# A change to a kernel

A Trainium2 kernel in Tile. Each change is traced through the code before it is run; then its result is given, and at the end why.

## The inputs

From the reference program:

~~~python
kernel_name = 'mk_gps_d2_gnn_r32_340c74'
~~~

The reference program's inputs, by name, type and shape:

~~~text
x: float32 [3125, 256]
src: int32 [50000]
dst: int32 [50000]
edge_attr_2: float32 [50000, 2]
edge_weight: float32 [50000]
L0_gnn_weight: float32 [256, 256]
L0_gnn_bias: float32 [256]
L0_mix_t: float32 [4]
L0_mix_w_qkv: float32 [256, 384]
L0_mix_mem_kv: float32 [2, 4, 32, 4]
L0_mix_w_out: float32 [128, 256]
L0_mix_b_out: float32 [256]
L0_mix_g_out: float32 [256]
L0_mix_g_pre: float32 [256]
L0_ffn_Wr: float32 [256, 8]
L0_ffn_W1s: float32 [256, 1024]
L0_ffn_b1s: float32 [1024]
L0_ffn_W2s: float32 [1024, 256]
L0_ffn_b2s: float32 [256]
L0_ffn_W1p: float32 [8, 256, 1024]
L0_ffn_b1p: float32 [8, 1024]
L0_ffn_W2p: float32 [8, 1024, 256]
L0_ffn_b2p: float32 [8, 256]
L1_gnn_W_forward: float32 [64, 256]
L1_gnn_W_reverse: float32 [64, 256]
L1_gnn_attn_forward: float32 [1, 4, 64]
L1_mix_Wqkv: float32 [1536, 256]
L1_mix_Wout: float32 [256, 512]
L1_mix_bout: float32 [256]
L1_ffn_W_gat: float32 [256, 16]
L1_ffn_att_src: float32 [4, 4]
L1_ffn_att_dst: float32 [4, 4]
L1_ffn_b_gat: float32 [16]
L1_ffn_ln_gamma: float32 [16]
L1_ffn_ln_beta: float32 [16]
L1_ffn_W1: float32 [4, 256, 512]
L1_ffn_b1: float32 [4, 512]
L1_ffn_W2: float32 [4, 512, 256]
L1_ffn_b2: float32 [4, 256]
L1_ffn_edge_index: int32 [2, 32768]
~~~

## The kernel

This version passes the check below. Parts that the changes do not touch are left out, as marked.

~~~python
from contextlib import ExitStack
import concourse.bass as bass
import concourse.tile as tile
from concourse import mybir
from concourse.masks import make_identity
from concourse._compat import with_exitstack
F32 = mybir.dt.float32
I32 = mybir.dt.int32
AF = mybir.ActivationFunctionType
OP = mybir.AluOpType
AX = mybir.AxisListType
PSUM = bass.MemoryType.PSUM
DRAM = bass.MemoryType.DRAM
N = 3125
D = 256
P = 125
NT = 25
CHUNKS = ((0, 4), (4, 4), (8, 4), (12, 4), (16, 3), (19, 3), (22, 3))
E = 50000
NJ = 391
LAST = E - 127 * NJ
GROUP = 8
TABLES = 4
LN_EPS = 1e-5
BIG = 1e30
def gather(nc, out, table, idx):
    nc.gpsimd.indirect_dma_start(
        out=out, out_offset=None, in_=table,
        in_offset=bass.IndirectOffsetOnAxis(ap=idx, axis=0))
def scatter(nc, table, idx, rows, add=False):
    kw = {"compute_op": OP.add} if add else {}
    nc.gpsimd.indirect_dma_start(
        out=table, out_offset=bass.IndirectOffsetOnAxis(ap=idx, axis=0),
        in_=rows, in_offset=None, **kw)
def row_bcast(ap, parts):
    return bass.AP(tensor=ap.tensor, offset=ap.offset, ap=[[0, parts], [1, ap.size()]])
def rows_of(table):
    return table.rearrange("(p t) d -> p t d", p=P)
class Kernel:
    def __init__(self, ctx, tc, a, out):
        self.tc, self.nc, self.a, self.out = tc, tc.nc, a, out
        self.const = ctx.enter_context(tc.tile_pool(name="const", bufs=1))
        self.dram = ctx.enter_context(tc.tile_pool(name="dram", bufs=1, space=DRAM))
    def constants(self):
        nc, a, c = self.nc, self.a, self.const
        self.x = c.tile([P, NT, D], F32, name="x")
        for t0, n in CHUNKS:
            nc.sync.dma_start(self.x[:, t0:t0 + n, :], rows_of(a["x"])[:, t0:t0 + n, :])
        self.ident = c.tile([128, 128], F32, name="ident")
        make_identity(nc, self.ident)
        self.below = c.tile([128, 128], F32, name="below")
# ... lines 52 to 54 left out
        self.spare = c.tile([128, 1], F32, name="spare")
        nc.gpsimd.iota(self.spare, pattern=[[0, 1]], base=N, channel_multiplier=1,
                       allow_small_or_imprecise_dtypes=True)
        self.eps = c.tile([128, 1], F32, name="eps")
        nc.vector.memset(self.eps, LN_EPS)
        self.ones = c.tile([128, 1], F32, name="ones")
# ... lines 61 to 63 left out
        self.cols = c.tile([128, total], F32, name="cols")
        self.col_at = {}
        with self.tc.tile_pool(name="c_s", bufs=1) as sp, \
                self.tc.tile_pool(name="c_p", bufs=1, space=PSUM) as pp:
            st = sp.tile([total, 128], F32, name="c_st")
# ... lines 69 to 75 left out
            pt = pp.tile([128, total], F32, name="c_pt")
            nc.tensor.transpose(pt, st, self.ident[:total, :total])
            nc.vector.tensor_copy(self.cols, pt)
    def col(self, name, i):
        j = self.col_at[name] + i
        return self.cols[:, j:j + 1]
    def bcast(self, pool, name, parts=P):
        v = self.a[name]
        t = pool.tile([parts, v.size()], F32, name="b_" + name)
        self.nc.sync.dma_start(t, row_bcast(v, parts))
        return t
    def layernorm(self, pool, psum, tag, xT, xn=None):
        nc = self.nc
        st = pool.tile([P, NT, 6], F32, name="ln_st" + tag)
        mv = pool.tile([P, NT, 2], F32, name="ln_mv" + tag)
        rs = pool.tile([P, NT], F32, name="ln_rs" + tag)
        for t0, n in CHUNKS:
# ... lines 93 to 97 left out
            nc.vector.reciprocal(rs[:, s], rs[:, s])
            if xn is not None:
                row = xn[:, s, :]
            else:
                row = pool.tile([P, 4, D], F32, name="ln_row" + tag, bufs=2)
            for i in range(n):
                t = t0 + i
                nc.vector.tensor_scalar(row[:, i, :], self.x[:, t, :], mv[:, t, 0:1], rs[:, t:t + 1],
                                        op0=OP.subtract, op1=OP.mult)
            for k in range(2):
                pt = psum.tile([128, 4, P], F32, name="ln_pt")
                for i in range(n):
                    nc.tensor.transpose(pt[:, i, :], row[:, i, k * 128:(k + 1) * 128],
                                        self.ident[:P, :P])
                nc.scalar.copy(xT[:, k, t0 * P:(t0 + n) * P],
                               pt[:, :n, :].rearrange("p a b -> p (a b)"))
    def token_matmul(self, out, xT, t, w):
        for k in range(2):
            self.nc.tensor.matmul(out, xT[:, k, t * P:(t + 1) * P], w[:, k, :],
                                  start=(k == 0), stop=(k == 1))
    def edge_column(self, pool, ap, dtype, name, width=1):
        nc = self.nc
        t = pool.tile([128, NJ, width], dtype, name=name)
        nc.vector.memset(t, 0)
        head = bass.AP(tensor=ap.tensor, offset=ap.offset, ap=[[NJ * width, 127], [1, NJ * width]])
        tail = bass.AP(tensor=ap.tensor, offset=ap.offset + 127 * NJ * width,
                       ap=[[LAST * width, 1], [1, LAST * width]])
        nc.sync.dma_start(t[:127].rearrange("p j w -> p (j w)"), head)
        nc.sync.dma_start(t[127:128, :LAST, :].rearrange("p j w -> p (j w)"), tail)
        return t if width > 1 else t.rearrange("p j w -> p (j w)")
    def same_target(self, pool, psum, idx_f, j0, n, weight, want_target):
        nc = self.nc
        S = pool.tile([128, GROUP, 128], F32, name="S", bufs=3)
        if want_target:
            cnt = pool.tile([128, GROUP], F32, name="cnt", bufs=2)
        for i0 in range(0, n, 4):
            m = min(4, n - i0)
            pt = psum.tile([128, 4, 128], F32, name="ptgt")
            for i in range(m):
                j = j0 + i0 + i
                nc.tensor.transpose(pt[:, i, :], idx_f[:, j:j + 1].to_broadcast([128, 128]), self.ident)
            for i in range(m):
                j = j0 + i0 + i
                one = idx_f[:, j:j + 1]
                if weight is None:
                    nc.vector.tensor_scalar(S[:, i0 + i, :], pt[:, i, :], one, None, op0=OP.is_equal)
                else:
                    nc.vector.tensor_scalar(S[:, i0 + i, :], pt[:, i, :], one, weight[:, j:j + 1],
                                            op0=OP.is_equal, op1=OP.mult)
                if want_target:
                    junk = pool.tile([128, 128], F32, name="junk", bufs=2)
                    nc.vector.scalar_tensor_tensor(junk, pt[:, i, :], one, self.below,
                                                   op0=OP.is_equal, op1=OP.mult,
                                                   accum_out=cnt[:, i0 + i:i0 + i + 1])
        if not want_target:
            return S, None
        nc.vector.tensor_scalar(cnt[:, :n], cnt[:, :n], 1.0, None, op0=OP.min)
        off = pool.tile([128, GROUP], F32, name="off", bufs=2)
        nc.vector.scalar_tensor_tensor(off[:, :n], idx_f[:, j0:j0 + n], self.spare, cnt[:, :n],
                                       op0=OP.subtract, op1=OP.mult)
        target = pool.tile([128, GROUP], I32, name="target", bufs=3)
        nc.vector.tensor_sub(target[:, :n], idx_f[:, j0:j0 + n], off[:, :n])
        return S, target
    def layer0_mix(self):
        nc, tc, a = self.nc, self.tc, self.a
        with ExitStack() as c:
            big = c.enter_context(tc.tile_pool(name="l0", bufs=1))
            ed = c.enter_context(tc.tile_pool(name="l0e", bufs=1))
            ps_t = c.enter_context(tc.tile_pool(name="l0pt", bufs=2, space=PSUM))
            ps_m = c.enter_context(tc.tile_pool(name="l0pm", bufs=2, space=PSUM))
            ps_a = c.enter_context(tc.tile_pool(name="l0pa", bufs=2, space=PSUM))
            ps_c = c.enter_context(tc.tile_pool(name="l0pc", bufs=1, space=PSUM))
            wg = big.tile([128, 2, D], F32, name="wg")
            nc.sync.dma_start(wg, a["L0_gnn_weight"].rearrange("(k p) m -> p k m", p=128))
            src = self.edge_column(ed, a["src"], I32, "e_src")
            dst = self.edge_column(ed, a["dst"], I32, "e_dst")
            wgt = self.edge_column(ed, a["edge_weight"], F32, "e_w")
            wqkv = big.tile([128, 2, 384], F32, name="wqkv")
            nc.sync.dma_start(wqkv, a["L0_mix_w_qkv"].rearrange("(k p) m -> p k m", p=128))
            wout = big.tile([128, D], F32, name="wout")
            nc.sync.dma_start(wout, a["L0_mix_w_out"])
            mem = big.tile([128, 2, 4], F32, name="mem")
# ... lines 180 to 184 left out
            ymix = big.tile([P, NT, D], F32, name="ymix")
            nc.vector.memset(ymix, 0.0)
            zrow = big.tile([128, D], F32, name="zrow")
            nc.vector.memset(zrow, 0.0)
            tabs = []
            for k in range(TABLES):
                tab = self.dram.tile([N + 128, D], F32, name=f"acc0_{k}")
                nc.sync.dma_start(rows_of(tab[:N]), ymix)
                nc.sync.dma_start(tab[N:], zrow)
                tabs.append(tab)
            xn = big.tile([P, NT, D], F32, name="xn")
            xT = big.tile([128, 2, N], F32, name="xT0")
            self.layernorm(big, ps_a, "0", xT, xn)
            sup = self.dram.tile([N, D], F32, name="support")
            for t0, n in CHUNKS:
                st = ed.tile([P, 4, D], F32, name="sup_st", bufs=2)
                for i in range(n):
                    pm = ps_a.tile([P, D], F32, name="ln_pt")
                    self.token_matmul(pm, xT, t0 + i, wg)
                    nc.scalar.copy(st[:, i, :], pm)
                nc.sync.dma_start(rows_of(sup)[:, t0:t0 + n, :], st[:, :n, :])
            src_f = ed.tile([128, NJ], F32, name="e_srcf")
            nc.vector.tensor_copy(src_f, src)
            def edges(j0):
                n = min(GROUP, NJ - j0)
                S, target = self.same_target(ed, ps_t, src_f, j0, n, wgt, True)
                for i in range(n):
                    j = j0 + i
                    g = ed.tile([128, D], F32, name="msg", bufs=6)
                    gather(nc, g, sup[:], dst[:, j:j + 1])
                    pm = ps_m.tile([128, D], F32, name="pmsg")
                    nc.tensor.matmul(pm, S[:, i, :], g, start=True, stop=True)
                    v = ed.tile([128, D], F32, name="summed", bufs=6)
                    nc.scalar.copy(v, pm)
                    scatter(nc, tabs[j % TABLES][:], target[:, i:i + 1], v, add=True)
            for j0 in range(0, NJ, GROUP):
                edges(j0)
            for k in range(2):
                nc.vector.tensor_scalar(wqkv[:, k, :], wqkv[:, k, :], self.col("L0_mix_g_pre", k), None,
                                        op0=OP.mult)
            rn = self.inverse_norm(big, ed, xn, "a")
            qkv = big.tile([P, NT, 384], F32, name="qkv")
            for t in range(NT):
                pm = ps_a.tile([P, 384], F32, name="ln_pt")
# ... lines 229 to 231 left out
            kmx = big.tile([P, 128], F32, name="kmx")
            nc.vector.tensor_reduce(kmx, k_.rearrange("p t d -> p d t"), AX.X, OP.max)
            pt = ps_a.tile([128, P], F32, name="ln_pt")
            nc.tensor.transpose(pt, kmx, self.ident[:P, :P])
            kcol = big.tile([128, 2], F32, name="kcol")
            nc.vector.tensor_reduce(kcol[:, 0:1], pt, AX.X, OP.max)
            nc.vector.tensor_reduce(kcol[:, 1:2], mem[:, 0, :], AX.X, OP.max)
            kmax = big.tile([128, 2], F32, name="kmax")
            nc.vector.tensor_tensor(kmax[:, 0:1], kcol[:, 0:1], kcol[:, 1:2], OP.max)
            nc.vector.tensor_scalar(kmax[:, 1:2], kmax[:, 0:1], -1.0, None, op0=OP.mult)
            pt = ps_a.tile([P, 128], F32, name="ln_pt")
            nc.tensor.transpose(pt, kmax[:, 0:1].to_broadcast([128, P]), self.ident)
            kb = big.tile([P, 128], F32, name="kb")
            nc.vector.tensor_copy(kb, pt)
            nc.vector.tensor_sub(k_, k_, kb[:, None, :].to_broadcast([P, NT, 128]))
            nc.scalar.activation(k_, k_, AF.Exp)
            kv_mem = big.tile([128, 2, 4], F32, name="kv_mem")
            nc.scalar.activation(kv_mem[:, 0, :], mem[:, 0, :], AF.Exp, bias=kmax[:, 1:2])
            nc.vector.tensor_copy(kv_mem[:, 1, :], mem[:, 1, :])
            memT = big.tile([4, 2, 128], F32, name="memT")
            for i in range(2):
                pt = ps_a.tile([4, 128], F32, name="ln_pt")
                nc.tensor.transpose(pt, kv_mem[:, i, :], self.ident)
                nc.vector.tensor_copy(memT[:, i, :], pt)
            qh = q.rearrange("p t (h d) -> p t h d", h=4)
            qs = big.tile([P, NT, 4], F32, name="qs")
# ... lines 258 to 260 left out
            qz = big.tile([P, NT, 4], F32, name="qz")
# ... lines 262 to 264 left out
            pc = ps_c.tile([128, 128], F32, name="pctx")
            pd = ps_c.tile([128, 1], F32, name="pden")
            for t in range(NT):
                nc.tensor.matmul(pc, v_[:, t, :], k_[:, t, :], start=(t == 0), stop=False)
                nc.tensor.matmul(pd, k_[:, t, :], self.ones[:P], start=(t == 0), stop=False)
            nc.tensor.matmul(pc, memT[:, 1, :], memT[:, 0, :], start=False, stop=True)
            nc.tensor.matmul(pd, memT[:, 0, :], self.ones[:4], start=False, stop=True)
            ctxT = big.tile([128, 128], F32, name="ctxT")
            nc.vector.memset(ctxT, 0.0)
# ... lines 274 to 276 left out
            den = big.tile([128, 1], F32, name="den")
            nc.vector.reciprocal(den, pd)
            pm = ps_a.tile([128, D], F32, name="ln_pt")
            nc.tensor.matmul(pm, ctxT, wout, start=True, stop=True)
            cw = big.tile([128, D], F32, name="cw")
            nc.vector.tensor_scalar(cw, pm, den, 32.0 ** -0.5, op0=OP.mult, op1=OP.mult)
            for t0, n in CHUNKS:
                pt = ps_a.tile([128, 4, P], F32, name="ln_pt")
                for i in range(n):
                    nc.tensor.transpose(pt[:, i, :], q[:, t0 + i, :], self.ident[:P, :P])
                qT = ed.tile([128, 4, P], F32, name="qT", bufs=2)
                nc.scalar.copy(qT[:, :n, :], pt[:, :n, :])
                for i in range(n):
                    pm = ps_a.tile([P, D], F32, name="ln_pt")
# ... lines 291 to 299 left out
            for t0, n in CHUNKS:
                s = slice(t0, t0 + n)
                for tab in tabs:
                    r = ed.tile([P, 4, D], F32, name="sup_st", bufs=2)
                    nc.sync.dma_start(r[:, :n, :], rows_of(tab[:N])[:, s, :])
                    nc.vector.tensor_add(self.x[:, s, :], self.x[:, s, :], r[:, :n, :])
    def inverse_norm(self, pool, work, x, tag):
        nc = self.nc
        r = pool.tile([P, NT], F32, name="rn" + tag)
        for t in range(NT):
            sq = work.tile([P, D], F32, name="sq", bufs=2)
            nc.scalar.activation(sq, x[:, t, :], AF.Square, accum_out=r[:, t:t + 1])
        nc.scalar.activation(r, r, AF.Sqrt)
        nc.vector.tensor_scalar(r, r, 1e-12, None, op0=OP.max)
        nc.vector.reciprocal(r, r)
        nc.vector.tensor_scalar(r, r, float(D) ** 0.5, None, op0=OP.mult)
        return r
    def top_two(self, pool, v, ne, tag):
        nc = self.nc
        tie = pool.tile([P, ne, ne], F32, name="tie" + tag)
# ... lines 320 to 322 left out
        mask = pool.tile([P, NT, ne], F32, name="mask" + tag)
        rank = pool.tile([P, NT, ne], F32, name="rank" + tag)
        for t0 in range(0, NT, 5):
            s = slice(t0, t0 + 5)
            shape = [P, 5, ne, ne]
            gt = pool.tile(shape, F32, name="gt" + tag)
            eq = pool.tile(shape, F32, name="eq" + tag)
# ... lines 330 to 338 left out
    def softmax_parts(self, pool, v, ne, tag):
        nc = self.nc
        mx = pool.tile([P, NT], F32, name="sm_mx" + tag)
        nc.vector.tensor_reduce(mx, v, AX.X, OP.max)
        ex = pool.tile([P, NT, ne], F32, name="sm_ex" + tag)
        nc.vector.tensor_sub(ex, v, mx[:, :, None].to_broadcast([P, NT, ne]))
        nc.scalar.activation(ex, ex, AF.Exp)
        return ex
    def normalise(self, pool, v, ne, tag):
        nc = self.nc
        z = pool.tile([P, NT], F32, name="nz" + tag)
        nc.vector.tensor_reduce(z, v, AX.X, OP.add)
        nc.vector.reciprocal(z, z)
        nc.vector.tensor_mul(v, v, z[:, :, None].to_broadcast([P, NT, ne]))
    def layer0_ffn(self):
        nc, tc, a = self.nc, self.tc, self.a
        NE, FC = 8, 8
        with ExitStack() as c:
            big = c.enter_context(tc.tile_pool(name="f0", bufs=1))
            wp = c.enter_context(tc.tile_pool(name="f0w", bufs=2))
            hp = c.enter_context(tc.tile_pool(name="f0h", bufs=2))
            ps_a = c.enter_context(tc.tile_pool(name="f0pa", bufs=2, space=PSUM))
            ps_h = c.enter_context(tc.tile_pool(name="f0ph", bufs=3, space=PSUM))
            ps_y = c.enter_context(tc.tile_pool(name="f0py", bufs=3, space=PSUM))
            wr = big.tile([128, 2, NE], F32, name="wr")
            nc.sync.dma_start(wr, a["L0_ffn_Wr"].rearrange("(k p) e -> p k e", p=128))
            b2 = big.tile([NE + 1, D], F32, name="b2")
            nc.sync.dma_start(b2[:NE, :], a["L0_ffn_b2p"])
            nc.sync.dma_start(b2[NE:, :], a["L0_ffn_b2s"][None, :])
            def weights(e):
                w1 = wp.tile([128, 2, FC * 128], F32, name="w1")
                w2 = wp.tile([128, FC, D], F32, name="w2")
                s1, s2 = (a["L0_ffn_W1s"], a["L0_ffn_W2s"]) if e < 0 else \
                    (a["L0_ffn_W1p"][e], a["L0_ffn_W2p"][e])
                nc.sync.dma_start(w1, s1.rearrange("(k p) f -> p k f", p=128))
                nc.sync.dma_start(w2, s2.rearrange("(c p) m -> p c m", p=128))
                return w1, w2
            xT = big.tile([128, 2, N], F32, name="xT1")
            with tc.tile_pool(name="f0l", bufs=1) as lp:
                self.layernorm(lp, ps_a, "1", xT)
            lg = big.tile([P, NT, NE], F32, name="lg")
            pl = ps_a.tile([P, NT, NE], F32, name="ln_pt")
# ... lines 381 to 386 left out
            gate = big.tile([P, NT, NE + 1], F32, name="gate")
# ... lines 388 to 391 left out
            gT = big.tile([NE + 1, N], F32, name="gT")
            for t0, n in CHUNKS:
                pt = ps_a.tile([NE + 1, 4, P], F32, name="ln_pt")
# ... lines 395 to 398 left out
            def hidden(e, w1, t0, n):
                h = hp.tile([128, FC, 4 * P], F32, name="h")
                for f in range(FC):
                    ph = ps_h.tile([128, 4 * P], F32, name="ph")
                    for k in range(2):
                        nc.tensor.matmul(ph[:, :n * P], w1[:, k, f * 128:(f + 1) * 128],
                                         xT[:, k, t0 * P:(t0 + n) * P], start=(k == 0), stop=(k == 1))
                    b = self.col("L0_ffn_b1s", f) if e < 0 else self.col("L0_ffn_b1p", e * FC + f)
                    nc.scalar.activation(h[:, f, :n * P], ph[:, :n * P], AF.Gelu, bias=b)
                return h
            def output(e, w2, t0, n, h):
                for i in range(n):
                    t = t0 + i
                    py = ps_y.tile([P, D], F32, name="py")
# ... lines 413 to 431 left out
    def layer1_mix(self):
        nc, tc, a = self.nc, self.tc, self.a
        W, HD = 68, 64
        half = 25 * GROUP
        with ExitStack() as c:
            ed = c.enter_context(tc.tile_pool(name="l1e", bufs=1))
# ... lines 438 to 440 left out
            dst_f = ed.tile([128, NJ], F32, name="e_dstf")
            nc.vector.tensor_copy(dst_f, dst)
            ex = ed.tile([128, NJ, 4], F32, name="e_ex")
            msgs = [ed.tile([128, half, W], F32, name="msgs0"), None]
            tab1 = self.dram.tile([N, 2 * W], F32, name="tab1")
            tabs = [self.dram.tile([N + 128, 260], F32, name=f"acc1_{k}") for k in range(TABLES)]
            gp = c.enter_context(tc.tile_pool(name="l1g", bufs=2))
            def collect(j0, j1):
                m0 = 0 if j0 < half else half
                mt = msgs[0] if j0 < half else msgs[1]
                for j in range(j0, j1, GROUP):
                    n = min(GROUP, j1 - j)
                    g = gp.tile([128, GROUP, 2 * W], F32, name="g1")
# ... lines 454 to 461 left out
            with ExitStack() as m:
                big = m.enter_context(tc.tile_pool(name="l1", bufs=1))
                wk = m.enter_context(tc.tile_pool(name="l1w", bufs=2))
                ps_a = m.enter_context(tc.tile_pool(name="l1pa", bufs=2, space=PSUM))
                ps_k = m.enter_context(tc.tile_pool(name="l1pk", bufs=4, space=PSUM))
                ps_c = m.enter_context(tc.tile_pool(name="l1pc", bufs=1, space=PSUM))
                wcat = big.tile([128, 2, 2 * W], F32, name="wcat")
                attn = big.tile([4, HD], F32, name="attn")
                nc.sync.dma_start(attn, a["L1_gnn_attn_forward"][0])
                attnT = big.tile([HD, 4], F32, name="attnT")
                pt = ps_a.tile([HD, 4], F32, name="ln_pt")
                nc.tensor.transpose(pt, attn, self.ident[:4, :4])
                nc.vector.tensor_copy(attnT, pt)
                for i, name in enumerate(("L1_gnn_W_forward", "L1_gnn_W_reverse")):
                    w = wk.tile([HD, D], F32, name="w_nat")
                    nc.sync.dma_start(w, a[name])
                    for k in range(2):
                        wk_ = w[:, k * 128:(k + 1) * 128]
                        pt = ps_a.tile([128, HD], F32, name="ln_pt")
                        nc.tensor.transpose(pt, wk_, self.ident[:HD, :HD])
                        nc.vector.tensor_copy(wcat[:, k, i * W:i * W + HD], pt)
                        pt = ps_a.tile([128, 4], F32, name="ln_pt")
                        nc.tensor.matmul(pt, wk_, attnT, start=True, stop=True)
                        nc.vector.tensor_copy(wcat[:, k, i * W + HD:(i + 1) * W], pt)
                xT = big.tile([128, 2, N], F32, name="xT2")
                with tc.tile_pool(name="l1l", bufs=1) as lp:
                    self.layernorm(lp, ps_a, "2", xT)
                for t0, n in CHUNKS:
                    st = wk.tile([P, 4, 2 * W], F32, name="t1_st")
                    for i in range(n):
                        pm = ps_a.tile([P, 2 * W], F32, name="ln_pt")
                        self.token_matmul(pm, xT, t0 + i, wcat)
                        nc.scalar.copy(st[:, i, :], pm)
                    nc.sync.dma_start(rows_of(tab1)[:, t0:t0 + n, :], st[:, :n, :])
                zero = wk.tile([128, 260], F32, name="zero", bufs=1)
                nc.vector.memset(zero, 0.0)
                for tab in tabs:
                    nc.sync.dma_start(rows_of(tab[:N]), zero[:P, None, :].to_broadcast([P, NT, 260]))
                    nc.sync.dma_start(tab[N:], zero)
                collect(0, half)
                self.galerkin(big, wk, ps_a, ps_k, ps_c, xT)
            gb = c.enter_context(tc.tile_pool(name="l1b", bufs=1))
            msgs[1] = gb.tile([128, NJ - half, W], F32, name="msgs1")
            collect(half, NJ)
            ps_t = c.enter_context(tc.tile_pool(name="l1pt", bufs=2, space=PSUM))
            ps_m = c.enter_context(tc.tile_pool(name="l1pm", bufs=3, space=PSUM))
            ps_s = c.enter_context(tc.tile_pool(name="l1ps", bufs=1, space=PSUM))
            for j0, j1, mt in ((0, half, msgs[0]), (half, NJ, msgs[1])):
                s = mt[:, :, HD:]
                nc.vector.scalar_tensor_tensor(ex[:, j0:j1, :], s, 0.2, s, op0=OP.mult, op1=OP.max)
            real = ed.tile([128, NJ], F32, name="e_real")
            nc.gpsimd.memset(real, 0.0)
# ... lines 514 to 516 left out
            mx = ed.tile([128, 4], F32, name="e_mx")
            nc.vector.tensor_reduce(mx, ex.rearrange("p j h -> p h j"), AX.X, OP.max)
            pt = ps_s.tile([4, 128], F32, name="psm")
            nc.tensor.transpose(pt, mx, self.ident)
            top = ed.tile([4, 1], F32, name="e_top")
            nc.vector.tensor_reduce(top, pt, AX.X, OP.max)
            pt = ps_s.tile([128, 4], F32, name="psm")
            nc.tensor.transpose(pt, top.to_broadcast([4, 128]), self.ident[:4, :4])
            nc.vector.tensor_copy(mx, pt)
            nc.vector.tensor_sub(ex, ex, mx[:, None, :].to_broadcast([128, NJ, 4]))
            nc.scalar.activation(ex, ex, AF.Exp)
            for j0 in range(0, NJ, GROUP):
                n = min(GROUP, NJ - j0)
                S, target = self.same_target(gb, ps_t, dst_f, j0, n, None, True)
                for i in range(n):
                    j = j0 + i
                    mt, jm = (msgs[0], j) if j < half else (msgs[1], j - half)
                    v = gb.tile([128, 260], F32, name="v1", bufs=4)
# ... lines 535 to 538 left out
                    pm = ps_m.tile([128, 260], F32, name="pmsg")
                    nc.tensor.matmul(pm, S[:, i, :], v, start=True, stop=True)
                    o = gb.tile([128, 260], F32, name="summed", bufs=6)
                    nc.scalar.copy(o, pm)
                    scatter(nc, tabs[j % TABLES][:], target[:, i:i + 1], o, add=True)
            for t0, n in CHUNKS:
                s = slice(t0, t0 + n)
                acc = None
                for tab in tabs:
                    r = gb.tile([P, 4, 260], F32, name="r1", bufs=4)
                    nc.sync.dma_start(r[:, :n, :], rows_of(tab[:N])[:, s, :])
                    if acc is None:
                        acc = r
                    else:
                        nc.vector.tensor_add(acc[:, :n, :], acc[:, :n, :], r[:, :n, :])
                den = gb.tile([P, 4, 4], F32, name="den1", bufs=2)
# ... lines 555 to 559 left out
    def galerkin(self, big, wk, ps_a, ps_k, ps_c, xT):
        nc, a = self.nc, self.a
        wkv = big.tile([128, 2, 1024], F32, name="wkv")
        for c4 in range(2):
            nat = wk.tile([128, 4, D], F32, name="nat4", bufs=1)
            nc.sync.dma_start(nat, a["L1_mix_Wqkv"][512 + 512 * c4:1024 + 512 * c4, :]
                              .rearrange("(c p) d -> p c d", p=128))
            for k in range(2):
                pt = ps_a.tile([128, 4, 128], F32, name="ln_pt")
                for i in range(4):
                    nc.tensor.transpose(pt[:, i, :], nat[:, i, k * 128:(k + 1) * 128], self.ident)
                nc.scalar.copy(wkv[:, k, 512 * c4:512 * c4 + 512],
                               pt.rearrange("p a b -> p (a b)"))
        pc = ps_c.tile([128, 4, 128], F32, name="pdots")
        for t in range(NT):
            kv = wk.tile([P, 16, 64], F32, name="kv")
            for i in range(2):
                pk = ps_k.tile([P, 512], F32, name="pk")
                self.token_matmul(pk, xT, t, wkv[:, :, 512 * i:512 * i + 512])
                nc.scalar.copy(kv[:, 8 * i:8 * i + 8, :].rearrange("p a b -> p (a b)"), pk)
            mu = wk.tile([P, 16], F32, name="kv_mu")
            nc.vector.tensor_reduce(mu, kv, AX.X, OP.add)
            nc.vector.tensor_scalar(mu, mu, 1.0 / 64, None, op0=OP.mult)
            nc.vector.tensor_sub(kv, kv, mu[:, :, None].to_broadcast([P, 16, 64]))
            sq = wk.tile([P, 16, 64], F32, name="kv_sq", bufs=1)
            nc.scalar.activation(sq, kv, AF.Square)
            var = wk.tile([P, 16], F32, name="kv_var")
# ... lines 587 to 589 left out
            both = wk.tile([P, 8], F32, name="kv_both")
            nc.vector.tensor_mul(both, var[:, 0:8], var[:, 8:16])
            nc.vector.tensor_mul(kv[:, 8:, :], kv[:, 8:, :], both[:, :, None].to_broadcast([P, 8, 64]))
            for hp in range(4):
                nc.tensor.matmul(pc[:, hp, :],
                                 kv[:, 8 + 2 * hp:10 + 2 * hp, :].rearrange("p a b -> p (a b)"),
                                 kv[:, 2 * hp:2 * hp + 2, :].rearrange("p a b -> p (a b)"),
                                 start=(t == 0 and hp == 0), stop=(t == NT - 1 and hp == 3),
                                 skip_group_check=True)
        dots = big.tile([128, 4, 128], F32, name="dots")
        nc.vector.memset(dots, 0.0)
        for s in (slice(0, 64), slice(64, 128)):
            nc.vector.tensor_copy(dots[s, :, s], pc[s, :, s])
        woT = big.tile([128, 4, D], F32, name="woT")
        nat = wk.tile([128, 2, 512], F32, name="nat4", bufs=1)
        nc.sync.dma_start(nat, a["L1_mix_Wout"].rearrange("(c p) f -> p c f", p=128))
        for cc in range(2):
            pt = ps_a.tile([128, 4, 128], F32, name="ln_pt")
            for i in range(4):
                nc.tensor.transpose(pt[:, i, :], nat[:, cc, i * 128:(i + 1) * 128], self.ident)
            nc.scalar.copy(woT[:, :, cc * 128:(cc + 1) * 128], pt)
        m2 = big.tile([128, 4, D], F32, name="m2")
        for hp in range(4):
            pm = ps_a.tile([128, D], F32, name="ln_pt")
            nc.tensor.matmul(pm, dots[:, hp, :], woT[:, hp, :], start=True, stop=True)
            nc.vector.tensor_scalar(m2[:, hp, :], pm, 1.0 / N, None, op0=OP.mult)
        wq = wk.tile([128, 4, D], F32, name="nat4", bufs=1)
        nc.sync.dma_start(wq, a["L1_mix_Wqkv"][0:512, :].rearrange("(c p) d -> p c d", p=128))
        g = big.tile([128, 2, D], F32, name="gm")
        for k in range(2):
            pm = ps_a.tile([128, D], F32, name="ln_pt")
# ... lines 621 to 626 left out
        for t in range(NT):
            pm = ps_k.tile([P, D], F32, name="pk")
            self.token_matmul(pm, xT, t, g)
            nc.vector.tensor_add(self.x[:, t, :], self.x[:, t, :], pm)
    def layer1_ffn(self):
        nc, tc, a = self.nc, self.tc, self.a
        NE, FC = 4, 4
        NJ2 = 256
        KT, SETS = 4, 3
        R = 32
        with ExitStack() as c:
            big = c.enter_context(tc.tile_pool(name="f1", bufs=1))
            ps_a = c.enter_context(tc.tile_pool(name="f1pa", bufs=2, space=PSUM))
            ps_h = c.enter_context(tc.tile_pool(name="f1ph", bufs=2, space=PSUM))
            ps_y = c.enter_context(tc.tile_pool(name="f1py", bufs=2, space=PSUM))
            ps_e = c.enter_context(tc.tile_pool(name="f1pe", bufs=2, space=PSUM))
            es = big.tile([128, NJ2], I32, name="g_src")
            nc.sync.dma_start(es, a["L1_ffn_edge_index"][0].rearrange("(p j) -> p j", p=128))
            edi = big.tile([128, NJ2], I32, name="g_dst")
            nc.sync.dma_start(edi, a["L1_ffn_edge_index"][1].rearrange("(p j) -> p j", p=128))
            ef = big.tile([128, NJ2], F32, name="g_dstf")
            nc.vector.tensor_copy(ef, edi)
            wgat = big.tile([128, 2, 16], F32, name="wgat")
            nc.sync.dma_start(wgat, a["L1_ffn_W_gat"].rearrange("(k p) m -> p k m", p=128))
            vec = {n: self.bcast(big, "L1_ffn_" + n)
                   for n in ("att_src", "att_dst", "b_gat", "ln_gamma", "ln_beta")}
            xT = big.tile([128, 2, N], F32, name="xT3")
            with tc.tile_pool(name="f1l", bufs=1) as lp:
                self.layernorm(lp, ps_a, "3", xT)
                srow = lp.tile([P, NT, 20], F32, name="srow")
                ph = ps_a.tile([P, NT, 16], F32, name="ln_pt")
# ... lines 658 to 661 left out
                prod = lp.tile([P, NT, 16], F32, name="prod")
                row = lp.tile([P, NT, R], F32, name="row0")
                nc.vector.memset(row, 0.0)
                for n, dest in (("att_src", srow[:, :, 16:20]), ("att_dst", row[:, :, 24:28])):
                    nc.vector.tensor_mul(prod, h, vec[n][:, None, :].to_broadcast([P, NT, 16]))
                    nc.vector.tensor_reduce(dest, prod.rearrange("p t (h k) -> p t h k", h=4), AX.X, OP.add)
                tabg = self.dram.tile([N, 20], F32, name="tabg")
                nc.sync.dma_start(rows_of(tabg[:]), srow)
                m = row[:, :, 0:4]
                nc.vector.tensor_add(prod[:, :, 0:4], srow[:, :, 16:20], row[:, :, 24:28])
                nc.vector.scalar_tensor_tensor(m, prod[:, :, 0:4], 0.2, prod[:, :, 0:4],
                                               op0=OP.mult, op1=OP.max)
                tabs = [self.dram.tile([N, R], F32, name=f"accg{k}") for k in range(KT * SETS)]
                for tab in tabs[1:]:
                    nc.sync.dma_start(rows_of(tab[:]), row)
                row1 = lp.tile([P, NT, R], F32, name="row1")
                nc.vector.tensor_copy(row1, row)
                nc.vector.memset(row1[:, :, 4:8], 1.0)
                nc.vector.tensor_copy(row1[:, :, 8:24], h)
                nc.sync.dma_start(rows_of(tabs[0][:]), row1)
            yp = c.enter_context(tc.tile_pool(name="f1y", bufs=1))
            y = yp.tile([P, NE, NT, D], F32, name="y")
            work = c.enter_context(ExitStack())
            wk = work.enter_context(tc.tile_pool(name="f1w", bufs=2))
            ga = work.enter_context(tc.tile_pool(name="f1g", bufs=2))
            steps = NJ2 // KT
            def fetch(g):
                gs = ga.tile([128, KT, 20], F32, name="gs", bufs=4)
                gd = ga.tile([128, KT, R], F32, name="gd", bufs=4)
                for k in range(KT):
                    j = g * KT + k
                    gather(nc, gs[:, k, :], tabg[:], es[:, j:j + 1])
                for k in range(KT):
                    j = g * KT + k
                    gather(nc, gd[:, k, :], tabs[(g % SETS) * KT + k][:], edi[:, j:j + 1])
                return gs, gd
            def fold(g, gs, gd):
                S = ga.tile([128, KT, 128], F32, name="gS")
                pt = ps_e.tile([128, KT, 128], F32, name="ge")
                for k in range(KT):
                    j = g * KT + k
                    nc.tensor.transpose(pt[:, k, :], ef[:, j:j + 1].to_broadcast([128, 128]), self.ident)
                for k in range(KT):
                    j = g * KT + k
                    nc.vector.tensor_scalar(S[:, k, :], pt[:, k, :], ef[:, j:j + 1], None, op0=OP.is_equal)
                pen = ga.tile([128, KT, 128], F32, name="gpen")
                nc.scalar.activation(pen, S, AF.Copy, scale=BIG, bias=-BIG)
                e = ga.tile([128, KT, 4], F32, name="g_e")
                nc.vector.tensor_add(e, gs[:, :, 16:20], gd[:, :, 24:28])
                nc.vector.scalar_tensor_tensor(e, e, 0.2, e, op0=OP.mult, op1=OP.max)
                m = ga.tile([128, KT, 4], F32, name="g_m")
                for k in range(KT):
                    pe = ps_e.tile([128, 4, 128], F32, name="ge")
                    for hh in range(4):
                        nc.tensor.transpose(pe[:, hh, :], e[:, k, hh:hh + 1].to_broadcast([128, 128]),
                                            self.ident)
                    tmp = ga.tile([128, 4, 128], F32, name="gtmp")
                    nc.vector.tensor_add(tmp, pe, pen[:, k, None, :].to_broadcast([128, 4, 128]))
                    nc.vector.tensor_reduce(m[:, k, :], tmp, AX.X, OP.max)
                nc.vector.tensor_tensor(m, m, gd[:, :, 0:4], OP.max)
                x8 = ga.tile([128, KT, 8], F32, name="g_x8")
                nc.vector.tensor_sub(x8[:, :, 0:4], gd[:, :, 0:4], m)
                nc.vector.tensor_sub(x8[:, :, 4:8], e, m)
                nc.scalar.activation(x8, x8, AF.Exp)
                v = ga.tile([128, KT, 20], F32, name="g_v")
                nc.vector.tensor_copy(v[:, :, 0:4], x8[:, :, 4:8])
                heads = [128, KT, 4, 4]
                nc.vector.tensor_mul(v[:, :, 4:20].rearrange("p k (h e) -> p k h e", h=4),
                                     gs[:, :, 0:16].rearrange("p k (h e) -> p k h e", h=4),
                                     x8[:, :, 4:8, None].to_broadcast(heads))
                pv = ps_a.tile([128, KT, 20], F32, name="ln_pt")
                for k in range(KT):
                    nc.tensor.matmul(pv[:, k, :], S[:, k, :], v[:, k, :], start=True, stop=True)
                nc.vector.tensor_copy(gd[:, :, 0:4], m)
                nc.vector.tensor_mul(gd[:, :, 4:8], gd[:, :, 4:8], x8[:, :, 0:4])
                acc = gd[:, :, 8:24].rearrange("p k (h e) -> p k h e", h=4)
                nc.vector.tensor_mul(acc, acc, x8[:, :, 0:4, None].to_broadcast(heads))
                nc.vector.tensor_add(gd[:, :, 4:24], gd[:, :, 4:24], pv)
                for k in range(KT):
                    j = g * KT + k
                    scatter(nc, tabs[(g % SETS) * KT + k][:], edi[:, j:j + 1], gd[:, k, :])
# ... lines 743 to 747 left out
            def weights(ei):
                w1 = wk.tile([128, 2, FC * 128], F32, name="fw1")
                nc.sync.dma_start(w1, a["L1_ffn_W1"][ei].rearrange("(k p) f -> p k f", p=128))
                w2 = wk.tile([128, FC, D], F32, name="fw2")
                nc.sync.dma_start(w2, a["L1_ffn_W2"][ei].rearrange("(c p) m -> p c m", p=128))
                b2 = wk.tile([P, D], F32, name="fb2")
                nc.sync.dma_start(b2, row_bcast(a["L1_ffn_b2"][ei], P))
                return w1, w2, b2
            def expert(ei, t0, n):
                if ei not in wts:
                    wts[ei] = weights(ei)
                w1, w2, b2 = wts[ei]
                hs = wk.tile([128, FC, 4 * P], F32, name="fh")
                for f in range(FC):
                    ph = ps_h.tile([128, 4 * P], F32, name="fph")
# ... lines 763 to 767 left out
                for i in range(n):
                    py = ps_y.tile([P, D], F32, name="fpy")
# ... lines 770 to 783 left out
            ga = c.enter_context(tc.tile_pool(name="f1m", bufs=2))
            agg = big.tile([P, NT, 16], F32, name="agg")
            nt = KT * SETS
            for t0 in range(0, NT, 5):
                s = slice(t0, t0 + 5)
                tr = ga.tile([P, nt, 5, R], F32, name="tr", bufs=1)
                for k, tab in enumerate(tabs):
                    nc.sync.dma_start(tr[:, k, :, :], rows_of(tab[:])[:, s, :])
                m = ga.tile([P, 5, 4], F32, name="tr_m")
                nc.vector.tensor_reduce(m, tr[:, :, :, 0:4].rearrange("p k t h -> p t h k"), AX.X, OP.max)
                cor = ga.tile([P, nt, 5, 4], F32, name="tr_c")
                nc.vector.tensor_sub(cor, tr[:, :, :, 0:4], m[:, None, :, :].to_broadcast([P, nt, 5, 4]))
                nc.scalar.activation(cor, cor, AF.Exp)
                for k in range(nt):
                    nc.vector.tensor_mul(tr[:, k, :, 4:8], tr[:, k, :, 4:8], cor[:, k, :, :])
                    o = tr[:, k, :, 8:24].rearrange("p t (h e) -> p t h e", h=4)
                    nc.vector.tensor_mul(o, o, cor[:, k, :, :, None].to_broadcast([P, 5, 4, 4]))
                tot = ga.tile([P, 5, 20], F32, name="tr_t")
                nc.vector.tensor_reduce(tot, tr[:, :, :, 4:24].rearrange("p k t c -> p t c k"), AX.X, OP.add)
                nc.vector.tensor_scalar(tot[:, :, 0:4], tot[:, :, 0:4], 1e-16, None, op0=OP.add)
                nc.vector.reciprocal(tot[:, :, 0:4], tot[:, :, 0:4])
# ... lines 805 to 807 left out
            def all_tiles(v):
                return v[:, None, :].to_broadcast([P, NT, 16])
            nc.vector.tensor_add(agg, agg, all_tiles(vec["b_gat"]))
            mu = ga.tile([P, NT], F32, name="s_mu", bufs=1)
            nc.vector.tensor_reduce(mu, agg, AX.X, OP.add)
            nc.vector.tensor_scalar(mu, mu, 1.0 / 16, None, op0=OP.mult)
            nc.vector.tensor_sub(agg, agg, mu[:, :, None].to_broadcast([P, NT, 16]))
            sq = ga.tile([P, NT, 16], F32, name="s_sq", bufs=1)
# ... lines 816 to 822 left out
            sc = ga.tile([P, NT, NE], F32, name="s_sc", bufs=1)
            nc.vector.tensor_reduce(sc, agg.rearrange("p t (h e) -> p t e h", h=4), AX.X, OP.add)
            nc.vector.tensor_scalar(sc, sc, 0.25, None, op0=OP.mult)
            with tc.tile_pool(name="f1s", bufs=1) as sp:
                mask = self.top_two(sp, sc, NE, "s")
# ... lines 828 to 830 left out
                for t0, n in CHUNKS:
                    for t in range(t0, t0 + n):
                        for ei in range(NE):
                            nc.vector.scalar_tensor_tensor(self.x[:, t, :], y[:, ei, t, :],
                                                           gate[:, t, ei:ei + 1], self.x[:, t, :],
                                                           op0=OP.mult, op1=OP.add)
                    nc.sync.dma_start(rows_of(self.out)[:, t0:t0 + n, :], self.x[:, t0:t0 + n, :])
@with_exitstack
def kernel_body(ctx: ExitStack, tc: tile.TileContext, a, out, upto=5):
    k = Kernel(ctx, tc, a, out)
    k.constants()
    phases = [k.layer0_mix, k.layer0_ffn, k.layer1_mix, k.layer1_ffn]
    for i, f in enumerate(phases):
        if i < upto:
            f()
    if upto < 4:
        tc.nc.sync.dma_start(rows_of(out), k.x)
_INS = [
    'x', 'src', 'dst', 'edge_attr_2', 'edge_weight', 'L0_gnn_weight', 'L0_gnn_bias', 'L0_mix_w_qkv',
# ... lines 850 to 856 left out
def kernel(**inputs):
# ... lines 858 to 864 left out
    for name in _INS:
        a = _np.ascontiguousarray(inputs[name])
        arrays[f"in_{name}_dram"] = a
        args[name] = nc.dram_tensor(f"in_{name}_dram", a.shape, _mybir.dt.from_np(a.dtype),
                                    kind="ExternalInput").ap()
    out = nc.dram_tensor("out_0_dram", (N, D), F32, kind="ExternalOutput").ap()
# ... lines 871 to 875 left out
~~~

## The check

Each version is built for the chip and then run in the instruction-level simulator with its race detector on. The run must end, and the outputs must be finite and agree with the reference within bounds. A version can fail by a data race, a semaphore race, a deadlock, NaN or inf, wrong values, a read of memory that it has not written, or a refusal by the build. The simulator fills memory that was never written with NaN and refuses most reads of bytes that still belong to an earlier tile. Tile gives a tile its slot at its first write; tiles of one tag take their slots in the order in which the code first writes them, while other ready work may be reordered; a deadlock over slots is found when the kernel is built. The race detector takes semaphore waits and drains, with what follows from them, as order. Queue order serves between TensorE's matmuls and transposes, except in the row-tile case below; on another engine it does not order a compute instruction's write after an earlier compute instruction's read, whatever the distance. It also counts as data races, when nothing orders them, two engines on one PSUM bank and 32-partition quadrant, reads included; two matmuls from different row tiles of one tiling mode into one bank and quadrant; and two Pool instructions in which different Q7 cores both read or both write the same 16 partitions, the cores being counted from each operand's start partition. A wait on an engine's compute instruction covers its earlier compute instructions. Most reads of SBUF or PSUM bytes last written under another tensor's name are refused, padding included.

## Change 1, to the kernel above

~~~diff
--- before.py
+++ after.py
@@ -125,14 +125,13 @@
         nc.sync.dma_start(t[:127].rearrange("p j w -> p (j w)"), head)
         nc.sync.dma_start(t[127:128, :LAST, :].rearrange("p j w -> p (j w)"), tail)
         return t if width > 1 else t.rearrange("p j w -> p (j w)")
-    def same_target(self, pool, psum, idx_f, j0, n, weight, want_target):
+    def same_target(self, pool, psum, ps_name, idx_f, j0, n, weight=None, room=GROUP):
         nc = self.nc
-        S = pool.tile([128, GROUP, 128], F32, name="S", bufs=3)
-        if want_target:
-            cnt = pool.tile([128, GROUP], F32, name="cnt", bufs=2)
+        S = pool.tile([128, room, 128], F32, name="S", bufs=3)
+        cnt = pool.tile([128, room], F32, name="cnt", bufs=2)
         for i0 in range(0, n, 4):
             m = min(4, n - i0)
-            pt = psum.tile([128, 4, 128], F32, name="ptgt")
+            pt = psum.tile([128, 4, 128], F32, name=ps_name)
             for i in range(m):
                 j = j0 + i0 + i
                 nc.tensor.transpose(pt[:, i, :], idx_f[:, j:j + 1].to_broadcast([128, 128]), self.ident)
@@ -144,18 +143,15 @@
                 else:
                     nc.vector.tensor_scalar(S[:, i0 + i, :], pt[:, i, :], one, weight[:, j:j + 1],
                                             op0=OP.is_equal, op1=OP.mult)
-                if want_target:
-                    junk = pool.tile([128, 128], F32, name="junk", bufs=2)
-                    nc.vector.scalar_tensor_tensor(junk, pt[:, i, :], one, self.below,
-                                                   op0=OP.is_equal, op1=OP.mult,
-                                                   accum_out=cnt[:, i0 + i:i0 + i + 1])
-        if not want_target:
-            return S, None
+                junk = pool.tile([128, 128], F32, name="junk", bufs=2)
+                nc.vector.scalar_tensor_tensor(junk, pt[:, i, :], one, self.below,
+                                               op0=OP.is_equal, op1=OP.mult,
+                                               accum_out=cnt[:, i0 + i:i0 + i + 1])
         nc.vector.tensor_scalar(cnt[:, :n], cnt[:, :n], 1.0, None, op0=OP.min)
-        off = pool.tile([128, GROUP], F32, name="off", bufs=2)
+        off = pool.tile([128, room], F32, name="off", bufs=2)
         nc.vector.scalar_tensor_tensor(off[:, :n], idx_f[:, j0:j0 + n], self.spare, cnt[:, :n],
                                        op0=OP.subtract, op1=OP.mult)
-        target = pool.tile([128, GROUP], I32, name="target", bufs=3)
+        target = pool.tile([128, room], I32, name="target", bufs=3)
         nc.vector.tensor_sub(target[:, :n], idx_f[:, j0:j0 + n], off[:, :n])
         return S, target
     def layer0_mix(self):
@@ -207,7 +203,7 @@
             nc.vector.tensor_copy(src_f, src)
             def edges(j0):
                 n = min(GROUP, NJ - j0)
-                S, target = self.same_target(ed, ps_t, src_f, j0, n, wgt, True)
+                S, target = self.same_target(ed, ps_t, "ptgt", src_f, j0, n, wgt)
                 for i in range(n):
                     j = j0 + i
                     g = ed.tile([128, D], F32, name="msg", bufs=6)
@@ -527,7 +523,7 @@
             nc.scalar.activation(ex, ex, AF.Exp)
             for j0 in range(0, NJ, GROUP):
                 n = min(GROUP, NJ - j0)
-                S, target = self.same_target(gb, ps_t, dst_f, j0, n, None, True)
+                S, target = self.same_target(gb, ps_t, "ptgt", dst_f, j0, n)
                 for i in range(n):
                     j = j0 + i
                     mt, jm = (msgs[0], j) if j < half else (msgs[1], j - half)
@@ -671,14 +667,14 @@
                 nc.vector.tensor_add(prod[:, :, 0:4], srow[:, :, 16:20], row[:, :, 24:28])
                 nc.vector.scalar_tensor_tensor(m, prod[:, :, 0:4], 0.2, prod[:, :, 0:4],
                                                op0=OP.mult, op1=OP.max)
-                tabs = [self.dram.tile([N, R], F32, name=f"accg{k}") for k in range(KT * SETS)]
+                tabs = [self.dram.tile([N + 128, R], F32, name=f"accg{k}") for k in range(KT * SETS)]
                 for tab in tabs[1:]:
-                    nc.sync.dma_start(rows_of(tab[:]), row)
+                    nc.sync.dma_start(rows_of(tab[:N]), row)
                 row1 = lp.tile([P, NT, R], F32, name="row1")
                 nc.vector.tensor_copy(row1, row)
                 nc.vector.memset(row1[:, :, 4:8], 1.0)
                 nc.vector.tensor_copy(row1[:, :, 8:24], h)
-                nc.sync.dma_start(rows_of(tabs[0][:]), row1)
+                nc.sync.dma_start(rows_of(tabs[0][:N]), row1)
             yp = c.enter_context(tc.tile_pool(name="f1y", bufs=1))
             y = yp.tile([P, NE, NT, D], F32, name="y")
             work = c.enter_context(ExitStack())
@@ -696,14 +692,7 @@
                     gather(nc, gd[:, k, :], tabs[(g % SETS) * KT + k][:], edi[:, j:j + 1])
                 return gs, gd
             def fold(g, gs, gd):
-                S = ga.tile([128, KT, 128], F32, name="gS")
-                pt = ps_e.tile([128, KT, 128], F32, name="ge")
-                for k in range(KT):
-                    j = g * KT + k
-                    nc.tensor.transpose(pt[:, k, :], ef[:, j:j + 1].to_broadcast([128, 128]), self.ident)
-                for k in range(KT):
-                    j = g * KT + k
-                    nc.vector.tensor_scalar(S[:, k, :], pt[:, k, :], ef[:, j:j + 1], None, op0=OP.is_equal)
+                S, target = self.same_target(ga, ps_e, "ge", ef, g * KT, KT, room=KT)
                 pen = ga.tile([128, KT, 128], F32, name="gpen")
                 nc.scalar.activation(pen, S, AF.Copy, scale=BIG, bias=-BIG)
                 e = ga.tile([128, KT, 4], F32, name="g_e")
@@ -738,8 +727,7 @@
                 nc.vector.tensor_mul(acc, acc, x8[:, :, 0:4, None].to_broadcast(heads))
                 nc.vector.tensor_add(gd[:, :, 4:24], gd[:, :, 4:24], pv)
                 for k in range(KT):
-                    j = g * KT + k
-                    scatter(nc, tabs[(g % SETS) * KT + k][:], edi[:, j:j + 1], gd[:, k, :])
+                    scatter(nc, tabs[(g % SETS) * KT + k][:], target[:, k:k + 1], gd[:, k, :])
             todo = []
             for ei in range(NE):
                 for ch in CHUNKS:
@@ -788,7 +776,7 @@
                 s = slice(t0, t0 + 5)
                 tr = ga.tile([P, nt, 5, R], F32, name="tr", bufs=1)
                 for k, tab in enumerate(tabs):
-                    nc.sync.dma_start(tr[:, k, :, :], rows_of(tab[:])[:, s, :])
+                    nc.sync.dma_start(tr[:, k, :, :], rows_of(tab[:N])[:, s, :])
                 m = ga.tile([P, 5, 4], F32, name="tr_m")
                 nc.vector.tensor_reduce(m, tr[:, :, :, 0:4].rearrange("p k t h -> p t h k"), AX.X, OP.max)
                 cor = ga.tile([P, nt, 5, 4], F32, name="tr_c")
~~~

### Trace

**Step 1. The hunks in order.**
- `same_target`: gains `ps_name` and `room`, loses `want_target`. `S`, `cnt`, `off`, `target` get `room` columns, and the PSUM tile takes its tag from `ps_name`.
- `junk`/`cnt` work becomes unconditional, and the early return goes.
- `edges` in `layer0_mix`: call with `"ptgt"`, `wgt`.
- `layer1_mix`: call with `"ptgt"`, no weight.
- `tabs` of `layer1_ffn`: twelve DRAM tiles grow to `[N + 128, R]`, and the initial stores go to `tab[:N]`.
- `fold`: `gS` and its own transposes are replaced by `same_target(ga, ps_e, "ge", ef, g * KT, KT, room=KT)`.
- `scatter` in `fold`: index `target[:, k:k + 1]` instead of `edi[:, j:j + 1]`.
- Final merge: reads `rows_of(tab[:N])`.

**Step 2. Do the two older calls still do the same?** Layer 0 passes `ps_t, "ptgt", src_f, j0, n, wgt`; the positions match `psum, ps_name, idx_f, j0, n, weight`. `room` is GROUP = 8, as before. Both calls had `want_target` True, so `cnt` and `junk` were already made. In layer 1, `weight=None` takes the same branch as the old `None`. The last group has j0 = 384, n = min(8, 7) = 7: i0 = 0 gives m = 4, i0 = 4 gives m = 3, and `cnt[:, :7]` is fully written by `accum_out` before the `min`. These two callers emit the same instructions as before.

**Step 3. The new call by hand.** First trip, g = 0: j0 = 0, n = 4, room 4. The loop `range(0, 4, 4)` runs once, m = 4, columns 0..3. Middle, g = 32: j0 = 128, columns 128..131. Last, g = 63: j0 = 252, columns 252..255, and `ef` has NJ2 = 256. Nothing exceeds `room`. `S` is `[128, 4, 128]`, so `activation(pen, S, ...)` matches `pen`, and `S[:, k, :]` stays the stationary operand of the `pv` matmul. All four `cnt` columns are written before `cnt[:, :n]` is read, and `off[:, :4]` and `target[:, :4]` are written whole.

**Step 4. Are the added instructions legal?** `scalar_tensor_tensor(junk, pt[:, i, :], one, self.below, ...)` has one PSUM tensor input and one from SBUF. The Trainium skill's PSUM page allows VectorE one tensor input from PSUM, and pointer scalars do not count, so `one` adds none. Outputs go to SBUF in fp32. The `off` instruction reads `ef` and `cnt` from SBUF, both starting at partition 0, so they do not begin in different quadrants. `target` is I32 from fp32 values no larger than 3125 + 127 = 3252, exact in fp32. `self.below` and `self.spare` live in `const`, still open; `spare` has its iota printed, while the fill of `below` is left out.

**Step 5. PSUM slots and a slot cycle.** The tag `"ge"` keeps tiles of 4·128·4 = 2048 bytes, one bank, two slots. The pools take 2 + 2 + 2 + 2 = 8 banks, unchanged. In one `fold` the order is `pt`, then `pe` for k = 0..3. `pt` now has eight Vector readers rather than four; all precede the first `pe` use in the code and none needs a later `ge` tile, so `pe` k = 1 can take the slot of `pt`. `junk` has two slots and no reader. `S` and `target` have three slots, freed by the matmuls and scatters of an earlier fold. No tile must be held for a later tile of its own tag. Transposes and Vector reads of one bank are ordered through the tile dependency.

**Step 6. Which value lands in which row?** Suppose partitions 10, 40 and 90 of a column share destination 700. `cnt` counts equal partners selected by `below`; with a strict triangle exactly one of the three has 0. The others are capped to 1, so off = 700 − (3125 + p) and target = 3125 + p. The one with 0 keeps 700. Does dropping two writers lose anything? `m` is a maximum over equal destinations through `pen`, `pv` sums `v` through `S`, and `gd` was gathered from the same row, so all three carry the same finished row. One write suffices. Spare rows are distinct per partition, so indices are unique within one DMA, which the DMA page asks of scatters.

The orientation of `below` does not matter. Its zero diagonal does, but layers 0 and 1 of the passing version use the same formula, and a nonzero diagonal there would send every sum to the spare rows.

**Step 7. Are rows 3125..3252 read unwritten?** They are no longer initialised: `rows_of(tab[:N])` stores 3125 rows only. The scatter is a plain write without `add`, so it does not read its destination. `gather(..., tabs[...][:], edi[:, j:j + 1])` names the whole table, but its rows come from `edi`, node indices below N. The merge uses `tab[:N]`. Spare rows are therefore write-only, and the highest target 3252 is the last row of N + 128 = 3253.

**Step 8. Does a later gather still follow the scatter?** Table set g % 3: fold 0 scatters to tables 0..3 and fetch 3 gathers them. Both name the same whole DRAM tile, so that dependency is tracked as before. The driver order between is left out; the index tile of the scatter is now `target`, written by Vector and read by the Pool DMA, a tracked dependency.

**Step 9. SBUF during the folds, in bytes per partition, 32-byte padding.** Const: x 25600, ident 512, below 512, three columns 96, cols about 384 (its `total` is left out) = 27104. `f1`: 3072 + 128 + 320 (five vectors taken as 16 wide) + xT3 25024 = 28544. y: 102400. `f1w`: 8192 + 8192 + 2048 + 16000 = 34432. `f1g` before: gs 1280, gd 2048, gS 4096, gpen 4096, g_e 128, g_m 128, gtmp 4096, g_x8 256, g_v 640 = 16768. Sum before: 209248.

Growth: S 3·2048 − 4096 = 2048, cnt 64, junk 1024, off 64, target 96 = 3296. Sum after: 212544 against about 208 KiB (208·1024 = 212992), a margin of a few hundred bytes.

Would `agg` (1600 bytes, in `big`) tip it to 214144? Its `tile()` call follows the replacement pool `f1m`, and a tile gets its slot at its first write; its writers, the first of them in left-out lines, come in or after the merge, when the fold tiles are done. On that reading it is not live beside them. The margin is thin, and left-out lines of `expert` could hold another tile, so this stays the main risk without being a shown fault.

**Step 10. Weighing.** Values, indices, PSUM and ordering all close. The riskiest new access is the scatter to spare rows, closed by `[N + 128, R]` together with the merge's `tab[:N]`. The remaining doubt is a build refusal over SBUF space, ahead of a refusal of the whole-table gather source. The forecast is a pass.

Verdict before the run: it passes the check (chance of passing: 69 in 100).

### Result

The version was refused by the build.

~~~text
ValueError: Not enough space for pool "f1g" with 19.59375 kb per partition, max_allocated=0 in MemoryType.SB. There was 18.3125 kb per partition left
  Pool allocated at kernel.py:682
  line 860, in kernel: kernel_body(tc, args, out)
~~~

## Trying a fix

Pool "f1g" needs 19.59375 kb, 20064 bytes per partition; 18.3125 kb, 18752 bytes, were left. It is 1312 too large. Step 9's pool sum agrees: 16768 before plus 3296. It put 20512 bytes beside the pool; the message shows 1760 fewer, of which `agg`, 1600 bytes in the open pool `big`, is likely the most. The line that sets it off is `S = pool.tile([128, room, 128], F32, name="S", bufs=3)`. The replaced `gS` took two slots of 2048 bytes from `f1g`'s default; the shared function now takes three. `cnt`, `junk`, `off` and `target` add 1248. A repair must free at least 1312 bytes. Returning the fold's `S` to two slots frees 2048, restores the old buffering there and leaves the two older callers their three.

~~~diff
--- before.py
+++ after.py
@@ -126,7 +126,7 @@
         nc.sync.dma_start(t[127:128, :LAST, :].rearrange("p j w -> p (j w)"), tail)
         return t if width > 1 else t.rearrange("p j w -> p (j w)")
-    def same_target(self, pool, psum, ps_name, idx_f, j0, n, weight=None, room=GROUP):
+    def same_target(self, pool, psum, ps_name, idx_f, j0, n, weight=None, room=GROUP, s_bufs=3):
         nc = self.nc
-        S = pool.tile([128, room, 128], F32, name="S", bufs=3)
+        S = pool.tile([128, room, 128], F32, name="S", bufs=s_bufs)
         cnt = pool.tile([128, room], F32, name="cnt", bufs=2)
         for i0 in range(0, n, 4):
@@ -693,5 +693,5 @@
                 return gs, gd
             def fold(g, gs, gd):
-                S, target = self.same_target(ga, ps_e, "ge", ef, g * KT, KT, room=KT)
+                S, target = self.same_target(ga, ps_e, "ge", ef, g * KT, KT, room=KT, s_bufs=2)
                 pen = ga.tile([128, KT, 128], F32, name="gpen")
                 nc.scalar.activation(pen, S, AF.Copy, scale=BIG, bias=-BIG)
~~~

The pool falls to 20064 − 2048 = 18016 bytes against 18752, leaving 736. Two slots of `S` cannot close a cycle: each fold makes one and its last reader is that fold's `pv` matmuls, as with `gS`. What the refusal hid is the run itself: the gathers name whole tables whose 128 spare rows start unwritten, though their indices stay below N, and the diagonal of `below` is in a left-out line. Both look sound, so a pass is likely. Chance of passing: 85 in 100.

The patched version passed the check.

The pass confirms that the pool fits with two `S` slots in the fold, and that gathers naming whole tables with unwritten spare rows are accepted; the patched version was not run on a chip. The patch cures the fault for the check and keeps the change's purpose. It gives up only the third copy of `S` in `fold`, which the earlier kernel did not have. That `agg` makes up most of the gap remains a likely reading.

## Why change 1 failed

The rule comes from the message: a pool is placed as one block, so the slots of all its tags must fit together in what the open pools leave. Before the change `gS` took the pool's default two slots, and the block had 1984 bytes to spare. The helper's `bufs=3` already stood in the code, but `fold` did not call it, so "f1g" never paid for it.

On a chip. The build refuses this version, so no program exists and nothing reaches a chip.

The trace in hindsight. Step 9 went wrong. Its size for "f1g" was exact, and it even formed 214144 with `agg`, above the 212992 it used as the limit. It then dropped `agg` because "a tile gets its slot at its first write". That rule gives a tile its slot inside a pool; the message shows a pool's whole size being placed. `agg = big.tile([P, NT, 16], F32, name="agg")` belongs to "f1", open throughout, so its 1600 bytes likely count while "f1g" is open.

Of the 1760 bytes missing from step 9's room, `agg` would explain 1600; 160 are not pinned by the printed lines. The unprinted width of `cols` did not matter: with no `cols` at all the sum with `agg` is 213760, still too much. Step 10 ranked this refusal as the leading doubt, yet forecast a pass. Its lesser doubt, the whole-table gather source, did no harm: the patched version keeps that source and passes.

To carry over. When a change puts more tiles into a pool, as by calling a shared helper with it, add up that pool with each tile's own `bufs` count, and count every tag of each pool still open, including, as `agg` likely shows, tiles whose `tile()` call comes later in the code.
